# Layer 0 expert stage: odd tiles transposed by Vector 32×32 blocks instead of the Tensor engine, with the other stages moved two steps later

A Trainium2 kernel in raw Bass, reviewed for correctness before it was run.

## The reference

~~~python
import numpy as np
import jax
import jax.numpy as jnp
def _softmax(x, axis=-1):
    return jax.nn.softmax(x, axis=axis)
def _gelu(x):
    return jax.nn.gelu(x, approximate=True)
def _silu(x):
    return jax.nn.silu(x)
def _sigmoid(x):
    return jax.nn.sigmoid(x)
def _layernorm(x, axis=-1, eps=1e-05):
    m = jnp.mean(x, axis=axis, keepdims=True)
    v = jnp.var(x, axis=axis, keepdims=True)
    return (x - m) / jnp.sqrt(v + eps)
def _scatter_add(tgt, idx, src, axis=0):
    return tgt.at[idx].add(src)
def _segment_sum(src, seg, n):
    return jax.ops.segment_sum(src, seg, n)
kernel_name = 'mk_adaln_d2_jaxref_r4_f7faf7'
def setup_inputs(seed: int=0):
    np.random.seed(seed)
    _w = jnp.asarray
    def _L0_attn_setup():
        import jax, jax.numpy as jnp
        import numpy as np
        B, T, C = (4, 1024, 256)
        H = 16
        D = C // H
        EPS = 1e-06
        def _phi(x):
            return jax.nn.elu(x) + 1.0
        key = jax.random.key(seed)
        k1, k2, k3 = jax.random.split(key, 3)
        x = jax.random.normal(k1, (B, T, C), dtype=jnp.float32)
        Wqkv = jax.random.normal(k2, (3 * C, C), dtype=jnp.float32) * (1.0 / np.sqrt(C))
        Wproj = jax.random.normal(k3, (C, C), dtype=jnp.float32) * (1.0 / np.sqrt(C))
        bproj = jnp.zeros((C,), dtype=jnp.float32)
        return {'x': x, 'Wqkv': Wqkv, 'Wproj': Wproj, 'bproj': bproj}
    _L0_attn_in = _L0_attn_setup()
    def _L0_ffn_setup():
        import jax, jax.numpy as jnp
        import numpy as np
        E, D, F = (8, 256, 1024)
        B, S = (4, 512)
        def _layernorm(x, g, b, eps=1e-05):
            mu = jnp.mean(x, axis=-1, keepdims=True)
            var = jnp.var(x, axis=-1, keepdims=True)
            return (x - mu) * jax.lax.rsqrt(var + eps) * g + b
        key = jax.random.key(seed)
        ks = jax.random.split(key, 5)
        return {'input_features': jax.random.normal(ks[0], (B, S, D), jnp.float32), 'centroids': jax.random.normal(ks[1], (E, D), jnp.float32) * 0.1, 'ln_g': jnp.ones((E, D), jnp.float32), 'ln_b': jnp.zeros((E, D), jnp.float32), 'w1': jax.random.normal(ks[2], (E, F, D), jnp.float32) * (1.0 / np.sqrt(D).astype(np.float32)), 'b1': jnp.zeros((E, F), jnp.float32), 'w2': jax.random.normal(ks[3], (E, D, F), jnp.float32) * (1.0 / np.sqrt(F).astype(np.float32)), 'b2': jnp.zeros((E, D), jnp.float32)}
    _L0_ffn_in = _L0_ffn_setup()
    _L0_c = _w((lambda *s: np.random.randn(*s).astype(np.float32) * 0.05)(8, 256))
    _L0_wmod = _w((lambda *s: np.random.randn(*s).astype(np.float32) * 0.05)(256, 6 * 256) * 256 ** (-0.5))
    def _L1_attn_setup():
        import jax, jax.numpy as jnp
        import numpy as np
        import math
        B, S, DM, H = (4, 1024, 256, 16)
        HD = DM // H
        key = jax.random.key(seed)
        ks = jax.random.split(key, 5)
        def xavier(k, shape):
            bound = math.sqrt(6.0 / (shape[0] + shape[1]))
            return jax.random.uniform(k, shape, jnp.float32, -bound, bound)
        return {'x': jax.random.normal(ks[0], (B, S, DM), jnp.float32), 'Wq': xavier(ks[1], (DM, DM)), 'Wk': xavier(ks[2], (DM, DM)), 'Wv': xavier(ks[3], (DM, DM)), 'Wfc': xavier(ks[4], (DM, DM))}
    _L1_attn_in = _L1_attn_setup()
    def _L1_ffn_setup():
        import jax, jax.numpy as jnp
        import numpy as np
        key = jax.random.key(seed)
        k0, k1, k2, k3 = jax.random.split(key, 4)
        B, S, D, F, E = (8, 512, 256, 512, 8)
        x = jax.random.normal(k0, (B, S, D), dtype=jnp.float32)
        Wg = jax.random.normal(k1, (D, E), dtype=jnp.float32) * 0.02
        W1 = jax.random.normal(k2, (E, D, F), dtype=jnp.float32) * 0.02
        W2 = jax.random.normal(k3, (E, F, D), dtype=jnp.float32) * 0.02
        return {'x': x, 'Wg': Wg, 'W1': W1, 'W2': W2}
    _L1_ffn_in = _L1_ffn_setup()
    _L1_c = _w((lambda *s: np.random.randn(*s).astype(np.float32) * 0.05)(8, 256))
    _L1_wmod = _w((lambda *s: np.random.randn(*s).astype(np.float32) * 0.05)(256, 6 * 256) * 256 ** (-0.5))
    _d = {'L0_attn_x': _L0_attn_in['x'], 'L0_attn_Wqkv': _L0_attn_in['Wqkv'], 'L0_attn_Wproj': _L0_attn_in['Wproj'], 'L0_attn_bproj': _L0_attn_in['bproj'], 'L0_ffn_centroids': _L0_ffn_in['centroids'], 'L0_ffn_ln_g': _L0_ffn_in['ln_g'], 'L0_ffn_ln_b': _L0_ffn_in['ln_b'], 'L0_ffn_w1': _L0_ffn_in['w1'], 'L0_ffn_b1': _L0_ffn_in['b1'], 'L0_ffn_w2': _L0_ffn_in['w2'], 'L0_ffn_b2': _L0_ffn_in['b2'], 'L0_c': _L0_c, 'L0_wmod': _L0_wmod, 'L1_attn_Wq': _L1_attn_in['Wq'], 'L1_attn_Wk': _L1_attn_in['Wk'], 'L1_attn_Wv': _L1_attn_in['Wv'], 'L1_attn_Wfc': _L1_attn_in['Wfc'], 'L1_ffn_Wg': _L1_ffn_in['Wg'], 'L1_ffn_W1': _L1_ffn_in['W1'], 'L1_ffn_W2': _L1_ffn_in['W2'], 'L1_c': _L1_c, 'L1_wmod': _L1_wmod}
    _x0 = _d['L0_attn_x']
    _d['L0_attn_x'] = jax.random.normal(jax.random.fold_in(jax.random.key(seed), 1), (8, 512, 256), dtype=_x0.dtype)
    del _x0
    return _d
def reference(L0_attn_x, L0_attn_Wqkv, L0_attn_Wproj, L0_attn_bproj, L0_ffn_centroids, L0_ffn_ln_g, L0_ffn_ln_b, L0_ffn_w1, L0_ffn_b1, L0_ffn_w2, L0_ffn_b2, L0_c, L0_wmod, L1_attn_Wq, L1_attn_Wk, L1_attn_Wv, L1_attn_Wfc, L1_ffn_Wg, L1_ffn_W1, L1_ffn_W2, L1_c, L1_wmod):
    def _L0_attn_ref(x, Wqkv, Wproj, bproj):
        import jax, jax.numpy as jnp
        import numpy as np
        B, T, C = (4, 1024, 256)
        H = 16
        D = C // H
        EPS = 1e-06
        def _phi(x):
            return jax.nn.elu(x) + 1.0
        b, t, c = x.shape
        qkv = jnp.einsum('btc,ec->bte', x, Wqkv)
        qkv = qkv.reshape(b, t, 3, H, D)
        q, k, v = (qkv[:, :, 0], qkv[:, :, 1], qkv[:, :, 2])
        q = _phi(q)
        k = _phi(k)
        kv = jnp.einsum('bnhd,bnhm->bhdm', k, v)
        k_sum = k.sum(axis=1)
        out = jnp.einsum('bnhd,bhdm->bnhm', q, kv)
        normalizer = jnp.einsum('bnhd,bhd->bnh', q, k_sum) + EPS
        out = out / normalizer[..., None]
        out = out.reshape(b, t, c)
        out = jnp.einsum('btc,oc->bto', out, Wproj) + bproj
        return out
    def _L0_ffn_ref(input_features, centroids, ln_g, ln_b, w1, b1, w2, b2):
        import jax, jax.numpy as jnp
        import numpy as np
        E, D, F = (8, 256, 1024)
        B, S = (4, 512)
        def _layernorm(x, g, b, eps=1e-05):
            mu = jnp.mean(x, axis=-1, keepdims=True)
            var = jnp.var(x, axis=-1, keepdims=True)
            return (x - mu) * jax.lax.rsqrt(var + eps) * g + b
        Bf, Sf, Df = input_features.shape
        x = input_features.reshape(-1, Df)
        aff = x @ centroids.T
        assign = jnp.argmax(aff, axis=1)
        order = jnp.argsort(assign)
        xs = x[order]
        es = assign[order]
        alpha = jax.nn.sigmoid(jnp.take_along_axis(aff[order], es[:, None], axis=1))
        nE = centroids.shape[0]
        y = jnp.zeros_like(xs)
        for e in range(nE):
            h = _layernorm(xs, ln_g[e], ln_b[e])
            h = jax.nn.relu(h @ w1[e].T + b1[e])
            ye = xs + h @ w2[e].T + b2[e]
            y = y + jnp.where((es == e)[:, None], ye, 0.0)
        out_sorted = alpha * y + (1.0 - alpha) * xs
        inv = jnp.argsort(order)
        return out_sorted[inv].reshape(Bf, Sf, Df)
    def _L1_attn_ref(x, Wq, Wk, Wv, Wfc):
        import jax, jax.numpy as jnp
        import numpy as np
        import math
        B, S, DM, H = (4, 1024, 256, 16)
        HD = DM // H
        b, s, dm = x.shape
        h, hd = (H, dm // H)
        Q = (x @ Wq.T).reshape(b, s, h, hd)
        K = (x @ Wk.T).reshape(b, s, h, hd)
        V = (x @ Wv.T).reshape(b, s, h, hd)
        scores = jnp.einsum('bshd,bstd->bsht', Q, K) / math.sqrt(hd)
        attn = jax.nn.softmax(scores, axis=-1)
        out = jnp.einsum('bsht,bstd->bshd', attn, V).reshape(b, s, dm)
        return out @ Wfc.T
    def _L1_ffn_ref(x, Wg, W1, W2):
        import jax, jax.numpy as jnp
        import numpy as np
        B, S, D = x.shape
        E = Wg.shape[1]
        T = B * S
        cap = max(1, T // E)
        xt = x.reshape(T, D)
        logits = xt @ Wg
        probs = jax.nn.softmax(logits, axis=-1)
        pT = probs.T
        _, top_idx = jax.lax.top_k(pT, cap)
        sel = jnp.zeros((E, T), dtype=bool).at[jnp.arange(E)[:, None], top_idx].set(True)
        masked = jnp.where(sel, pT, -jnp.inf)
        assigned = sel.any(axis=0)
        tok2exp = jnp.where(assigned, jnp.argmax(masked, axis=0), jnp.argmax(pT, axis=0))
        weights = jnp.take_along_axis(probs, tok2exp[:, None], axis=1)[:, 0]
        out = jnp.zeros_like(xt)
        for e in range(E):
            gate = jnp.where(tok2exp == e, weights, 0.0)
            h = jax.nn.gelu(xt @ W1[e], approximate=False) @ W2[e]
            out = out + gate[:, None] * h
        return out.reshape(B, S, D)
    x = L0_attn_x
    mod = (_silu(L0_c) @ L0_wmod).reshape(L0_c.shape[0], 6, 1, -1)
    sa, ca, ga, sb, cb, gb = (mod[:, 0], mod[:, 1], mod[:, 2], mod[:, 3], mod[:, 4], mod[:, 5])
    ga = (2 * (ga >= 0) - 1) * jnp.maximum(jnp.abs(ga), 0.25)
    gb = (2 * (gb >= 0) - 1) * jnp.maximum(jnp.abs(gb), 0.25)
    h = _layernorm(x, axis=-1) * (1 + ca) + sa
    x = x + ga * _L0_attn_ref(h, L0_attn_Wqkv, L0_attn_Wproj, L0_attn_bproj)
    h = _layernorm(x, axis=-1) * (1 + cb) + sb
    x = x + gb * _L0_ffn_ref(h, L0_ffn_centroids, L0_ffn_ln_g, L0_ffn_ln_b, L0_ffn_w1, L0_ffn_b1, L0_ffn_w2, L0_ffn_b2)
    mod = (_silu(L1_c) @ L1_wmod).reshape(L1_c.shape[0], 6, 1, -1)
    sa, ca, ga, sb, cb, gb = (mod[:, 0], mod[:, 1], mod[:, 2], mod[:, 3], mod[:, 4], mod[:, 5])
    ga = (2 * (ga >= 0) - 1) * jnp.maximum(jnp.abs(ga), 0.25)
    gb = (2 * (gb >= 0) - 1) * jnp.maximum(jnp.abs(gb), 0.25)
    h = _layernorm(x, axis=-1) * (1 + ca) + sa
    x = x + ga * _L1_attn_ref(h, L1_attn_Wq, L1_attn_Wk, L1_attn_Wv, L1_attn_Wfc)
    h = _layernorm(x, axis=-1) * (1 + cb) + sb
    x = x + gb * _L1_ffn_ref(h, L1_ffn_Wg, L1_ffn_W1, L1_ffn_W2)
    return x
_drawn_inputs = setup_inputs
def setup_inputs(seed=0):
    import zlib
    import numpy as np
    out = dict(_drawn_inputs(seed))
    spreads = {'L0_attn_bproj': (0.0, 0.1),
     'L0_ffn_ln_g': (1.0, 0.2),
     'L0_ffn_ln_b': (0.0, 0.536),
     'L0_ffn_b1': (0.0, 0.53),
     'L0_ffn_b2': (0.0, 0.372)}
    factors = {'L1_ffn_Wg': 8.0, 'L1_ffn_W1': 8.0, 'L1_ffn_W2': 8.0}
    for name, (base, spread) in spreads.items():
        noise = np.random.default_rng([zlib.crc32(name.encode()), seed]).standard_normal(out[name].shape)
        drawn = base * np.exp(spread * noise) if base else spread * noise
        out[name] = jnp.asarray(drawn.astype(out[name].dtype))
    for name, factor in factors.items():
        out[name] = (out[name] * factor).astype(out[name].dtype)
    return out
~~~

## The kernel before

This version passed the check below.

Parts that the change does not touch are left out, as marked.

~~~python
from contextlib import ExitStack
import numpy as np
import concourse.bass as bass
from concourse import mybir
ALU = mybir.AluOpType
ACT = mybir.ActivationFunctionType
AX = mybir.AxisListType
F32 = mybir.dt.float32
I32 = mybir.dt.int32
U32 = mybir.dt.uint32
P = 128
B, S, D = 8, 512, 256
T = B * S
NT = T // P
TB = S // P
C = D // P
H, HD = 16, 16
E = 8
F0, F1 = 1024, 512
NTILE = NT + E - 1
CAP = T // E
DEEP = 6
LN_EPS = 1e-5
ATT_EPS = 1e-6
PROB_BITS = 30
SA, CA, GA, SB_, CB, GB = range(6)
def constants():
# ... lines 28 to 32 left out
    iota_e = np.tile(np.arange(E) - E, (P, 1))
    restart = np.tile((np.arange(E * NT) % NT != 0), (P, 1))
    count = np.tile(np.arange(P), (P, 1))
    tile_at = np.tile(np.arange(NTILE) * P, (P, 1))
# ... lines 37 to 40 left out
N_CONST = 4 * P + E + E * NT + 2 * H + P + NTILE + NT + P
def two_layer_kernel(nc, a):
    ctx = ExitStack()
    with ctx:
        def sbuf(name, cols, dt=F32):
            return ctx.enter_context(nc.sbuf_tensor(name, [P, cols], dt))
        def sem(name):
            return ctx.enter_context(nc.semaphore(name))
# ... lines 49 to 69 left out
        psall = ctx.enter_context(nc.psum_tensor("psall", [P, 8 * 512], F32))
# ... lines 71 to 96 left out
        mod_d = nc.dram_tensor("mod_rows", [B, 2 * 6 * D], F32).ap()
        fin_d = [nc.dram_tensor(f"ffn_rows{l}", [T + 1, 3 * D], F32).ap() for l in range(2)]
        nx_d = nc.dram_tensor("attn_rows", [T, 2 * D], F32).ap()
# ... lines 100 to 189 left out
        PH = P // HD
        PW = P + PH
# ... lines 192 to 208 left out
        AFTER_STAT, AFTER_N, AFTER_QKV, AFTER_O, AFTER_H = range(5)
# ... lines 210 to 277 left out
        def attn0_vector(eng):
# ... lines 279 to 291 left out
            def gather_moments(which):
                st_, mv_, _ = stat_sets[which - 1]
                ch.sync()
                for k in range(TB):
                    last = eng.bn_aggr(mv_[:, 2 * k:2 * k + 2], st_[:, 6 * k:6 * k + 6])
                last.then_inc(ev[f"mv{which}"], 1)
            def stats_x(b):
                eng.wait_ge(s_x if b else s_x0, 16)
                wait_some(eng, ev["n"], b)
                moments(1, [x3[:, b * TB + k, :] for k in range(TB)])
# ... lines 302 to 315 left out
            def phi_k(k):
                def stage(b):
                    eng.wait_ge(ev["ek"], b * TB + (k + 1))
                    eng.scalar_tensor_tensor(fk3[:, k, :], fk3[:, k, :], 1.0, ps[k % 2][:, 0:D], ALU.min, ALU.add).then_inc(ev["phik"], 1)
                return stage
            def mask_kv(b):
                eng.wait_ge(ev["kvo"], b + 1)
# ... lines 323 to 364 left out
            def stats_h(b):
                eng.wait_ge(ev["h"], b * 2 + 2)
                moments(3, [h3[:, k, :] for k in range(TB)])
                gather_moments(3)
            def norm_rows(b):
                _, mv_, rs_ = stat_sets[2]
                eng.wait_ge(ev["rs3"], b + 1)
# ... lines 372 to 420 left out
            batch_steps([(AFTER_O, divide), (AFTER_H, norm_h), (AFTER_N, turn_mean_x), (AFTER_N, first_mods), (AFTER_QKV, phi_q), (AFTER_QKV, second_mods),
                         (AFTER_QKV, phi_k(0)), (AFTER_QKV, phi_k(1)), (AFTER_H, stats_h), (AFTER_O, add_attention), (AFTER_O, stats_sum),
                         (AFTER_QKV, phi_k(2)), (AFTER_O, gather_sum), (AFTER_QKV, phi_k(3)), (AFTER_H, norm_rows), (AFTER_QKV, mask_kv),
                         (AFTER_STAT, stats_x)],
                        [(AFTER_O, last_steps)])
        def attn0_gpsimd(eng):
# ... lines 427 to 439 left out
            def add_h(b):
                late = b >= B - 2
                if late:
                    eng.wait_ge(ev["h"], 2 * b + 2)
                    eng.wait_ge(ev["gx"], b)
                else:
                    eng.wait_ge(ev["n2"], b + 1)
                    eng.wait_ge(ev["hTT"], b + 1)
                gated = n3 if late else h3
                eng.tensor_tensor(gated, h_rows(b), bc_mid(modbc[:, b, 3, :], TB), ALU.mult).then_inc(ev["gh"], 1)
                eng.wait_ge(ev["gh"], b + 1)
# ... lines 451 to 453 left out
        def attn0_scalar(eng):
# ... lines 455 to 458 left out
            def rstd_of(which, seen):
                _, mv_, rs_ = stat_sets[which - 1]
                def stage(b):
                    eng.wait_ge(ev[f"mv{which}"], seen(b))
                    var = mv_.rearrange("p (k s) -> p k s", s=2)[:, :, 1]
                    ch_ln.do(eng.activation(rs_, var, ACT.Ln, bias=eps_t[:, :]))
                    eng.activation(rs_, rs_, ACT.Exp, scale=-0.5).then_inc(ev[f"rs{which}"], 1)
                return stage
            def first_mods(b):
                if b == 0:
# ... lines 469 to 494 left out
            def keep_kv(k):
                def stage(b):
                    eng.wait_ge(ev["kv"], b * TB + (k + 1))
                    if k == 0:
# ... lines 499 to 502 left out
                    eng.activation(ps[k % 2][:, 0:D], ps[k % 2][:, 0:D], ACT.Relu).then_inc(ev["ek"], 1)
                return stage
            def copy_oT(b):
                eng.wait_ge(ev["oT"], b + 1)
# ... lines 507 to 509 left out
            def copy_hT(b):
                eng.wait_ge(ev["hTT"], b + 1)
                if b >= B - 2:
                    eng.wait_ge(ev["aff"], scored(b - 1))
                    eng.activation(fq, psall[:, 0:2 * 512], ACT.Copy).then_inc(ev["hTc"], 1)
                else:
                    eng.wait_ge(ev["pr"], b + 2)
                    eng.activation(o0T.rearrange("p c n -> p (c n)"), psall[:, 4 * 512:6 * 512], ACT.Copy).then_inc(ev["hTc"], 1)
            def keep_scores(b):
                eng.wait_ge(ev["aff"], scored(b))
                scores = ps[0][:, P:2 * P].rearrange("p (k n) -> p k n", k=TB)[:, :, 0:E] if b < B - 2 else ps[0][:, 0:TB * E].rearrange("p (k n) -> p k n", k=TB)
                eng.activation(key3[:, b * TB:(b + 1) * TB, :], scores, ACT.Copy).then_inc(ev["key"], 1)
            def keep_turned_scores(b):
# ... lines 523 to 570 left out
        def attn0_tensor(eng):
# ... lines 572 to 590 left out
            def kv_proj(tiles):
                def stage(b):
                    for k in tiles:
                        if k >= 2:
                            eng.wait_ge(ev["phik"], b * TB + (k - 1))
                        elif k == 0:
                            wait_some(eng, ev["key"], b - 2)
                        for c in range(C):
                            last = eng.matmul(ps[k % 2][:, :], h0T[:, c, k * P:(k + 1) * P], wqkv[:, c, D:3 * D], start=c == 0, stop=c == C - 1)
                        last.then_inc(ev["kv"], 1)
                return stage
            def kv_sum(b):
                eng.wait_ge(ev["phiq"], b + 1)
# ... lines 604 to 610 left out
            def attend(b):
# ... lines 612 to 618 left out
                last.then_inc(ev["att"], 1)
            def turn(src, at, b, ready, done, parts=1):
                for k in range(TB):
                    if k % (TB // parts) == 0:
                        eng.wait_ge(ev[ready], b * parts + (k * parts // TB + 1))
                    for c in range(C):
                        last = eng.transpose(ps[at + c][:, k * P:(k + 1) * P], src[:, k, c * P:(c + 1) * P], ident)
                last.then_inc(ev[done], 1)
            def turn_n(b):
# ... lines 628 to 633 left out
            def turn_h(b):
                if b >= B - 2:
                    eng.wait_ge(ev["key"], b)
                    turn(h3, 0, b, "h", "hTT", 2)
                else:
                    eng.wait_ge(ev["pa"], b + 2)
                    turn(h3, 4, b, "h", "hTT", 2)
# ... lines 641 to 648 left out
            def score(b):
# ... lines 650 to 656 left out
                for k in range(TB):
                    for c in range(C):
                        last = eng.matmul(ps[0][:, k * E:(k + 1) * E], (fq3 if b >= B - 2 else o0T)[:, c, k * P:(k + 1) * P], cent[:, c, :], start=c == 0, stop=c == C - 1)
                last.then_inc(ev["aff"], 1)
            def turn_scores(b):
# ... lines 662 to 703 left out
            batch_steps([(AFTER_QKV, q_proj), (AFTER_QKV, second_mods), (AFTER_H + 1, turn_scores), (AFTER_O, turn_o), (AFTER_QKV, kv_proj((0, 1))), (AFTER_O, project),
                         (AFTER_QKV, kv_proj((2, 3))), (AFTER_H, turn_h), (AFTER_N, turn_n), (AFTER_QKV, kv_sum), (AFTER_H, score), (AFTER_QKV, attend)],
                        [(AFTER_H + 1, turn_scores), (AFTER_O, last_steps)])
        cv = Carve(vs)
        onehot, eqx, rank = (cv(NT * E) for _ in range(3))
        cv = Carve(extra)
        incl, tmp = cv(NT * E), cv(NT * E)
        cmp = vs[:, NT * E:NT * E + (NTILE + 1) * E]
        cv = Carve(proj_bias)
        mx, amin, texp_f = cv(NT), cv(NT), cv(NTILE + 1)
# ... lines 714 to 717 left out
        held = cr(NT * 2 * NTILE).rearrange("p (t n w) -> p t n w", n=NTILE, w=2)
        assert cr.at <= NT * D - NT * P
        cr.at = NT * D - NT * P
        low_hot = cr(NT * P).rearrange("p (t n) -> p t n", n=P)
        cv = Carve(whi)
        ODD, EVEN = (1, 3, 5, 7), (2, 4, 6)
        N_ODD, N_CAND = len(ODD), len(ODD) + len(EVEN) + 1
# ... lines 725 to 731 left out
        ROUNDS = PROB_BITS // 3
        LIFT = 2.0 ** 64
        LOW_PART = 4
# ... lines 735 to 764 left out
        def invert_dve(eng, ch, layer):
# ... lines 766 to 769 left out
            for n in range(0, NT, NT // LOW_PART):
                part = slice(n, n + NT // LOW_PART)
                if layer == 0 and n >= NT // 2:
                    eng.wait_ge(s_fin, 16 * (2 + 2 * (B - 2 + (2 if n > NT // 2 else 1))))
                ch.put(eng.tensor_tensor(tile_hot[:, part], bc_last(base_f[:, part], NTILE), bc_mid(tile_at, NT // LOW_PART), ALU.is_equal))
                eng.tensor_tensor(low_hot[:, part, :], bc_mid(count, NT // LOW_PART), bc_last(low_f[:, part], P), ALU.is_equal)
# ... lines 776 to 788 left out
        def keep_tokens(eng, ch):
            pairs = ps[2][:, 0:2 * NTILE].rearrange("p (n w) -> p n w", w=2)
            ch.put(eng.tensor_copy(slot_w[:, :], pairs[:, :, 1]))
            eng.tensor_scalar(tok_i[:, :], pairs[:, :, 0], float(T), None, ALU.add).then_inc(p_tok, 1)
            ch.sync()
        p_one, p_pre, p_exp, p_low, p_inv, p_tok = (sem("p_" + n) for n in "one pre exp low inv tok".split())
        cx = Carve(x)
        cx.at = DEEP * 3 * D
        wqkv1 = cx(C * 3 * D).rearrange("p (c n) -> p c n", c=C)
        b2bc = cx(E * D).rearrange("p (e d) -> p e d", e=E)
        cr = Carve(vs)
        cr.at = 3 * NT * E
        g0T = cr(C * E).rearrange("p (c e) -> p c e", c=C)
        be0T = cr(C * E).rearrange("p (c e) -> p c e", c=C)
        b1T = cr(F0 // P * E).rearrange("p (f e) -> p f e", e=E)
        def plan0_sync(eng):
            eng.wait_ge(ev["aff"], scored(B - 1))
            load_w2(eng, 3)
            load_w2(eng, 5, 3)
            eng.wait_ge(s_fin, 16 * (2 + 2 * B))
            eng.dma_start(g0T, a["ln_gT"]).then_inc(s_bias, 16)
            eng.dma_start(be0T, a["ln_bT"]).then_inc(s_bias, 16)
            eng.dma_start(b1T, a["b1T"]).then_inc(s_bias, 16)
            eng.dma_start(b2bc, a["b2"].unsqueeze(0).broadcast_to([P, E, D])).then_inc(s_bias, 16)
        def plan0_vector(eng):
            ch = dve["chain"]
            eng.wait_ge(ev["key"], B)
            choose(eng, ch).then_inc(p_one, 1)
            turn_mean(eng, B)
            ch.put(eng.tensor_copy(tw3[:, :, 0], token_less_all))
            eng.wait_ge(p_exp, 1)
            ch.do(eng.tensor_scalar(weight, weight, 1.0, None, ALU.add))
            ch.do(eng.reciprocal(weight, weight))
            place(eng, ch, 0)
            eng.wait_ge(s_fin, 16 * (2 + 2 * (B - 2)))
            invert_dve(eng, ch, 0)
            eng.wait_ge(p_inv, 1)
            keep_tokens(eng, ch)
        def plan0_tensor(eng):
            hold_clock(eng, 8)
            eng.wait_ge(p_one, 1)
            prefix_pe(eng, onehot, p_pre)
            hold_clock(eng, 30)
            invert_pe(eng, 0).then_inc(p_inv, 1)
        s_in = [sem(f"s_in{i}") for i in range(DEEP)]
        class Tile:
            def __init__(self, i, at):
                self.j, self.par, self.pairs = i * DEEP + at, at % 2, i * (DEEP // 2) + at // 2
                self.slot, self.rounds = at % DEEP, i + at // DEEP
                self.static = isinstance(i, int)
            def after(self, n):
                return not self.static or self.j >= n
        def pipeline(eng, stages, head, count=NTILE):
            def step(i, at):
                for lag, stage in stages:
                    if not isinstance(i, int) or 0 <= at - lag < count:
                        stage(Tile(i, at - lag))
            for at in range(head):
                step(0, at)
            turns = (count - head) // DEEP
            with eng.Fori(0, turns) as i:
                for k in range(DEEP):
                    step(i, head + k)
            for at in range(head + DEEP * turns, count + max(lag for lag, _ in stages)):
                step(0, at)
        def expert_stage(layer, tag, cv, cx, src_d, dst_d, rounds_before, w_up, w_down, nf, prep_in, hidden_act, bias_row, waits):
            normed = bias_row is not None
            wide = 2 * D if normed else D
            xin = [cx(3 * D) for _ in range(DEEP)]
            inT = [cv(D) for _ in range(2)]
            w_now = cv(C * nf * P).rearrange("p (c n) -> p c n", c=C)
            hidT = [cv(nf * P) for _ in range(2)]
            fout = [cv(wide) for _ in range(2)]
            ln = [(small[:, o:o + 6], small[:, o + 6:o + 8], small[:, o + 8:o + 9]) for o in (0, 9)]
            nbank = nf * P // 512
            names = "tin inT w half up act dn y sum" + (" b bs mv ln rs out" if normed else "")
            e_ = {n: sem(f"{tag}_{n}") for n in names.split()}
            s_st = [sem(f"{tag}_st{i}") for i in range(2)]
            b_in, b_up, b_dn = ps[0], [ps[1:1 + nbank], ps[3:3 + nbank]], ps[5:7]
            head = 7
            def expert_of(eng, t):
                return eng.value_load(tile_expert[0:1, bass.ds(t.j, 1)], min_val=0, max_val=E - 1)
            def on_sync(eng):
                eng.wait_ge(p_tok, layer + 1)
                eng.wait_ge(e_["tin"], 3)
                waits(eng, "sync")
                for par in range(2):
                    eng.wait_ge(s_st[par], 16 * ((NTILE + 1 - par) // 2))
            def on_gpsimd(eng):
                eng.wait_ge(p_tok, layer + 1)
                def fetch_rows(j):
                    wait_some(eng, e_["sum"], j - DEEP + 1)
                    eng.indirect_dma_start(xin[j % DEEP], None, src_d, bass.IndirectOffsetOnAxis(tok_i[:, j:j + 1].bitcast(U32), 0),
                                           bounds_check=T, oob_is_err=False).then_inc(s_in[j % DEEP], 16)
                def put_rows(j):
                    eng.wait_ge(e_["out" if normed else "sum"], j + 1)
                    eng.indirect_dma_start(dst_d, bass.IndirectOffsetOnAxis(tok_i[:, j:j + 1].bitcast(U32), 0), fout[j % 2], None,
                                           bounds_check=T - 1, oob_is_err=False).then_inc(s_st[j % 2], 16)
                for s in range(NTILE + DEEP):
                    if s < NTILE:
                        fetch_rows(s)
                    if s >= DEEP:
                        put_rows(s - DEEP)
            def on_tensor(eng):
                waits(eng, "tensor")
                hold_clock(eng, 25)
                eng.wait_ge(p_tok, layer + 1)
                def turn_in(t):
                    eng.wait_ge(s_in[t.slot], (t.rounds + 1 + rounds_before[t.slot]) * 16)
                    if t.after(1):
                        eng.wait_ge(e_["inT"], t.j)
                    for c in range(C):
                        last = eng.transpose(b_in[:, c * P:(c + 1) * P], xin[t.slot][:, c * P:(c + 1) * P], ident)
                    last.then_inc(e_["tin"], 1)
                def up(t):
                    eng.wait_ge(e_["inT"], t.j + 1)
                    eng.wait_ge(e_["w"], t.j + (2 if t.after(1) else 1))
                    if t.after(2):
                        eng.wait_ge(e_["act"], t.j - 1)
                    for f in range(nf):
                        if t.static and t.j == 1 and f == nf // 2:
                            eng.wait_ge(e_["w"], 3)
                        for c in range(C):
                            last = eng.matmul(b_up[t.par][f // 4][:, (f % 4) * P:(f % 4 + 1) * P], w_now[:, c, f * P:(f + 1) * P],
                                              inT[t.par][:, c * P:(c + 1) * P], start=c == 0, stop=c == C - 1)
                        if t.static and t.j == 0 and f == nf // 2 - 1:
                            last.then_inc(e_["half"], 1)
                    last.then_inc(e_["up"], 1)
                def down(t):
                    e = expert_of(eng, t)
                    eng.wait_ge(e_["act"], t.j + 1)
                    if not t.after(1):
                        waits(eng, "down")
                    if t.after(2):
                        eng.wait_ge(e_["sum"], t.j - 1)
                    for f in range(nf):
                        last = eng.matmul(b_dn[t.par][:, 0:D], hidT[t.par][:, f * P:(f + 1) * P],
                                          w_down[:, bass.ds(e, 1), f, :].rearrange("p o n -> p (o n)"),
                                          start=f == 0, stop=f == nf - 1)
                    last.then_inc(e_["dn"], 1)
                pipeline(eng, [(0, turn_in), (1, up), (2, down)], head)
            def on_scalar(eng):
                eng.wait_ge(p_tok, layer + 1)
                waits(eng, "scalar")
                def act_in(t):
                    e = expert_of(eng, t)
                    eng.wait_ge(e_["tin"], t.j + 1)
                    if t.after(2):
                        eng.wait_ge(e_["up"], t.j - 1)
                    settle(eng)
                    prep_in(eng, e, inT[t.par], b_in).then_inc(e_["inT"], 1)
                def act_hidden(t):
                    e = expert_of(eng, t)
                    eng.wait_ge(e_["up"], t.j + 1)
                    if t.after(2):
                        eng.wait_ge(e_["dn"], t.j - 1)
                    settle(eng)
                    hidden_act(eng, e, hidT[t.par], b_up[t.par]).then_inc(e_["act"], 1)
                def rstd(t):
                    _, mv_, rs_ = ln[t.par]
                    eng.wait_ge(e_["mv"], t.j + 1)
                    eng.activation(rs_, mv_[:, 1:2], ACT.Ln, bias=eps_t[:, :]).then_inc(e_["ln"], 1)
                    eng.wait_ge(e_["ln"], t.j + 1)
                    eng.activation(rs_, rs_, ACT.Exp, scale=-0.5).then_inc(e_["rs"], 1)
                pipeline(eng, ([(3, rstd)] if normed else []) + [(0, act_in), (1, act_hidden)], head)
            def on_vector(eng):
                waits(eng, "vector")
                def fetch_weights(t):
                    e = expert_of(eng, t)
                    if t.static and t.j == 1:
                        eng.wait_ge(e_["half"], 1)
                        settle(eng)
                        first = slice(0, nf * P // 2)
                        eng.tensor_copy(w_now[:, :, first], w_up[:, bass.ds(e, 1)].rearrange("p o c n -> p (o c) n")[:, :, first]).then_inc(e_["w"], 1)
                    if t.after(1):
                        eng.wait_ge(e_["up"], t.j)
                    settle(eng)
                    w_of_e = w_up[:, bass.ds(e, 1)].rearrange("p o c n -> p (o c) n")
                    part = slice(nf * P // 2 if t.static and t.j == 1 else 0, nf * P)
                    eng.tensor_copy(w_now[:, :, part], w_of_e[:, :, part]).then_inc(e_["w"], 1)
                def out_rows(t):
                    total = fout[t.par][:, wide - D:wide]
                    ffn = b_dn[t.par][:, 0:D]
                    if normed:
                        e = expert_of(eng, t)
                    eng.wait_ge(e_["dn"], t.j + 1)
                    eng.wait_ge(s_in[t.slot], (t.rounds + 1 + rounds_before[t.slot]) * 16)
                    if t.after(2):
                        eng.wait_ge(s_st[t.par], t.pairs * 16)
                    settle(eng)
                    if normed:
                        eng.tensor_tensor(total, ffn, bias_row(e), ALU.add).then_inc(e_["b"], 1)
                        eng.wait_ge(e_["b"], t.j + 1)
                        settle(eng)
                        ffn = total
                    eng.scalar_tensor_tensor(total, ffn, slot_w[:, bass.ds(t.j, 1)], xin[t.slot][:, 2 * D:], ALU.mult, ALU.mult).then_inc(e_["y"], 1)
                    eng.wait_ge(e_["y"], t.j + 1)
                    eng.tensor_tensor(total, total, xin[t.slot][:, D:2 * D], ALU.add).then_inc(e_["sum"], 1)
                    if normed:
                        st_, mv_, _ = ln[t.par]
                        eng.wait_ge(e_["sum"], t.j + 1)
                        settle(eng)
                        eng.bn_stats(st_, total).then_inc(e_["bs"], 1)
                        eng.wait_ge(e_["bs"], t.j + 1)
                        settle(eng)
                        eng.bn_aggr(mv_, st_).then_inc(e_["mv"], 1)
                def norm_rows(t):
                    _, mv_, rs_ = ln[t.par]
                    eng.wait_ge(e_["rs"], t.j + 1)
                    eng.tensor_scalar(fout[t.par][:, 0:D], fout[t.par][:, D:2 * D], mv_[:, 0:1], rs_, ALU.subtract, ALU.mult).then_inc(e_["out"], 1)
                pipeline(eng, [(0, fetch_weights)] + ([(3, norm_rows)] if normed else []) + [(2, out_rows)], head)
            return on_sync, on_gpsimd, on_tensor, on_scalar, on_vector
        cv = Carve(rows)
        def waits0(eng, who):
            if who == "sync":
                eng.dma_start(wqkv1, a["wqkv1"]).then_inc(s_wa, 16)
                for k in range(TB):
                    eng.dma_start(wfc[k * 32:(k + 1) * 32].rearrange("r j n -> r (j n)"), a["wfc"]).then_inc(s_wa, 16)
                eng.dma_start(wg, a["wg"]).then_inc(s_wa, 16)
            elif who in ("vector", "scalar"):
                eng.wait_ge(s_bias, 64)
                if who == "vector":
                    eng.wait_ge(s_w1, 16)
            elif who == "down":
                eng.wait_ge(s_w2, 16 * W2_LOADS)
        def prep0(eng, e, dst, bank):
            for c in range(C):
                last = eng.activation(dst[:, c * P:(c + 1) * P], bank[:, c * P:(c + 1) * P], ACT.Identity,
                                      scale=g0T[:, c, bass.ds(e, 1)], bias=be0T[:, c, bass.ds(e, 1)])
            return last
        def relu0(eng, e, dst, banks):
            for f in range(F0 // P):
                last = eng.activation(dst[:, f * P:(f + 1) * P], banks[f // 4][:, (f % 4) * P:(f % 4 + 1) * P], ACT.Relu,
                                      bias=b1T[:, f, bass.ds(e, 1)])
            return last
        def bias0(e):
            return b2bc[:, bass.ds(e, 1), :].rearrange("p o d -> p (o d)")
        w_at = Carve(rows)
        w_at.at = 2 * D + C * F0 + 2 * F0 + 2 * 2 * D
        wfc = w_at(H // 2 * D).rearrange("p (j n) -> p j n", j=H // 2)
        wg = w_at(C * E).rearrange("p (c e) -> p c e", c=C)
        f0_sync, f0_gpsimd, f0_tensor, f0_scalar, f0_vector = expert_stage(0, "f0", cv, Carve(x), fin_d[0], nx_d, [0] * DEEP, wlo[:, :].rearrange("p (e c n) -> p e c n", e=E, c=C),
                     whi[:, :].rearrange("p (e f n) -> p e f n", e=E, n=D), F0 // P, prep0, relu0, bias0, waits0)
        GR = P // 8
        QD = 32
        HH = H // 2
        VW = 2 * HD
        cv = Carve(whi)
        zqk = [cv(P * H).rearrange("p (t h) -> p t h", h=H) for _ in range(2)]
        zk = [cv(P * H).rearrange("p (t h) -> p t h", h=H) for _ in range(2)]
        ebd = [cv(GR * P).rearrange("p (g n) -> p g n", g=GR) for _ in range(2)]
        sc = [cv(GR * 32).rearrange("p (g n) -> p g n", n=32) for _ in range(3)]
        oT = cv(HH * P).rearrange("p (j t) -> p j t", j=HH)
        h1 = [rows[:, i * D:(i + 1) * D] for i in range(2 + TB)]
        yb = cv(TB * D).rearrange("p (k d) -> p k d", d=D)
        cw = Carve(wlo)
# ... lines 1045 to 1054 left out
        FIRST_LAST = NT - TB
        LAST = range(FIRST_LAST, NT)
        def one_of(two_and_last, t):
            return two_and_last[t % 2 if t < FIRST_LAST else 2 + t - FIRST_LAST]
        b_s = psall[:, 0:4 * 512].rearrange("p (g n) -> p g n", g=GR)
        b_y = [ps[k][:, 0:D] for k in range(TB)]
# ... lines 1061 to 1065 left out
        v_d = nc.dram_tensor("v_turn", [NT, P, D], F32).ap()
        LAG_N, LAG_V, LAG_VST, LAG_QK, LAG_VLD, LAG_S = 2, 3, 4, 6, 7, 10
        LAG_MX, LAG_EX, LAG_ET, LAG_PV, LAG_Y = 11, 12, 13, 14, 15
        LAG_XLD, LAG_ROW, LAG_X, LAG_H = 14, 16, 19, 20
        def tile_steps(stages, project_steps=None):
            for s in range(NT + LAG_Y):
                for lag, stage in project_steps if project_steps and (s - LAG_Y) % TB == TB - 1 else stages:
                    if 0 <= s - lag < NT:
                        stage(s - lag)
        def done_by(t, lag, other, steps_ago=0):
            return min(max(t + lag - other - steps_ago + 1, 0), NT)
# ... lines 1077 to 1086 left out
        with nc.Block() as block:
# ... lines 1088 to 1165 left out
            def _(eng):
# ... lines 1167 to 1198 left out
                def stats_sum(t):
                    eng.wait_ge(c_["xa"], t + 1)
                    ln = one_of(ln2, t)
                    ch.do(eng.bn_stats(ln[0], xr[t // TB % 3][:, t % TB, :]))
                    eng.bn_aggr(ln[1], ln[0]).then_inc(c_["mv2"], 1)
                def norm2(t):
                    m3 = mod3[t // TB % 2]
                    h, (_, mean, rstd) = one_of(h1, t), one_of(ln2, t)
                    eng.wait_ge(c_["rs2"], t + 1)
                    if t < FIRST_LAST:
                        wait_some(eng, c_["tH"], t - 1)
                        wait_some(eng, s_hst[t % 2], t // 2, 16)
                    ch.do(eng.scalar_tensor_tensor(h, xr[t // TB % 3][:, t % TB, :], mean[:, 0:1], m3[:, 1, :], ALU.subtract, ALU.mult))
                    eng.scalar_tensor_tensor(h, h, rstd, m3[:, 2, :], ALU.mult, ALU.add).then_inc(c_["h"], 1)
                tile_steps([(LAG_H, norm2), (LAG_ET, turn_exp), (LAG_X, stats_sum), (LAG_MX, max_scores), (LAG_EX, sum_exp),
                            (LAG_Y, gate_attention)])
# ... lines 1215 to 1221 left out
            def _(eng):
# ... lines 1223 to 1226 left out
                def rstd2(t):
                    ln = one_of(ln2, t)
                    if t < FIRST_LAST:
                        wait_some(eng, c_["h"], t - 1)
                    eng.wait_ge(c_["mv2"], t + 1)
                    eng.activation(ln[2], ln[1][:, 1:2], ACT.Ln, bias=eps_t[:, :]).then_inc(s_l, 1)
                    eng.wait_ge(s_l, t + 1)
                    eng.activation(ln[2], ln[2], ACT.Exp, scale=-0.5).then_inc(c_["rs2"], 1)
                def shift_h(t):
                    b, k = t // TB, t % TB
# ... lines 1237 to 1252 left out
                def compact(quads, done):
                    def stage(t):
                        eng.wait_ge(c_["ss"], t + 1)
                        wait_some(eng, c_["et"], t - 2)
# ... lines 1257 to 1259 left out
                        if done:
                            last.then_inc(c_["comp"], 1)
                    return stage
                def exps(t):
                    eng.wait_ge(c_["sub"], t + 1)
# ... lines 1265 to 1294 left out
            def _(eng):
# ... lines 1296 to 1326 left out
                def project(t):
                    if t % TB == TB - 1:
                        eng.wait_ge(c_["oT"], t + 1)
                        wait_some(eng, c_["comp"], done_by(t, LAG_Y, LAG_S, 1))
                        for j in range(HH):
                            for k in range(TB):
                                at = slice(k * QD, (k + 1) * QD)
                                last = eng.matmul(b_y[k], oT[at, j, :], wfc[at, j, :], start=j == 0, stop=j == HH - 1)
                        last.then_inc(c_["y"], 1)
                def turn_h(t):
# ... lines 1337 to 1343 left out
                def weigh(t):
# ... lines 1345 to 1349 left out
                    for g in range(4):
                        for half in range(2):
                            for k in range(TB):
                                cell = (k * GR + 4 * p + g) * VW
                                v_at = slice(cell, cell + VW) if half else slice(cell + HD, cell + HD + VW)
                                e8 = ebd[t % 2][:, 4 * k + g, :].rearrange("p (t h) -> p t h", h=H)
                                last = eng.matmul(b_pv[k * QD:(k + 1) * QD, g * 8 * HH:(g + 1) * 8 * HH], vp[b % 3][:, v_at],
# ... lines 1357 to 1365 left out
                def scores(t):
# ... lines 1367 to 1371 left out
                    for g in range(4):
                        for k in range(TB):
                            at, tok = slice(k * QD, k * QD + HD), slice(32 * p + 8 * g, 32 * p + 8 * g + 8)
                            last = eng.matmul(b_s[:, 4 * k + g, :], zqk[b % 2][at, tok, :].rearrange("p t h -> p (t h)"),
                                              zk[b % 2][at, tok, :].rearrange("p t h -> p (t h)"), start=True, stop=True)
                    last.then_inc(c_["ss"], 1)
                b_unread = ps[7][:, D:D + P]
# ... lines 1379 to 1404 left out
        f1_sync, f1_gpsimd, f1_tensor, f1_scalar, f1_vector = expert_stage(1, "f1", Carve(rows), Carve(x), fin_d[1], a["out"],
                     [(NTILE - slot + DEEP - 1) // DEEP for slot in range(DEEP)], wlo[:, 0:8192].rearrange("p (e c n) -> p e c n", e=E, c=C),
                     wlo[:, 8192:16384].rearrange("p (e f n) -> p e f n", e=E, n=D), F1 // P, prep1, gelu1, None, waits1)
        q_key, q_cand, q_odd, q_thr, q_mark, q_act, q_pe = (
            sem("q_" + n) for n in "key cand odd thr mark act pe".split())
        def act_did(what, i=0):
            return {"exp": 1, "keyE": 2, "under": 3 + 2 * i, "even": 4 + 2 * i}[what]
# ... lines 1412 to 1415 left out
        with nc.Block() as block:
# ... lines 1417 to 1493 left out
            def _(eng):
# ... lines 1495 to 1499 left out
                for i in range(ROUNDS):
                    eng.matmul(ps[i % 2][:, 0:N_CAND], same_e, bias_of, start=True, stop=False)
                    hold_clock(eng, 7 if i else 11)
                    eng.wait_ge(q_odd, i + 1)
                    eng.wait_ge(q_act, act_did("even", i))
# ... lines 1505 to 1522 left out
def kernel(L0_attn_x, L0_attn_Wqkv, L0_attn_Wproj, L0_attn_bproj, L0_ffn_centroids, L0_ffn_ln_g, L0_ffn_ln_b,
# ... lines 1524 to 1527 left out
    def k_major(w):
        w = np.asarray(w)
        w = w.reshape(*w.shape[:-2], w.shape[-2] // P, P, w.shape[-1])
        return np.ascontiguousarray(np.moveaxis(w, -2, 0))
    def turned(w):
        return np.swapaxes(np.asarray(w), -1, -2)
    def by_head(wq, wk):
        return np.concatenate([turned(w).reshape(D, H, HD) for w in (wq, wk)], 2).reshape(D, 2 * D)
    arrays = {
        "x": np.asarray(L0_attn_x).reshape(T, D),
        "wqkv0": k_major(turned(L0_attn_Wqkv)),
        "wproj0": k_major(turned(L0_attn_Wproj)),
        "bproj": np.asarray(L0_attn_bproj),
        "cent": k_major(turned(L0_ffn_centroids)),
        "ln_gT": k_major(turned(L0_ffn_ln_g)),
        "ln_bT": k_major(turned(L0_ffn_ln_b)),
        "w1": k_major(turned(L0_ffn_w1)).reshape(P, -1),
        "b1T": k_major(turned(L0_ffn_b1)),
        "w2": k_major(turned(L0_ffn_w2)).reshape(P, -1),
        "b2": np.asarray(L0_ffn_b2),
        "cT": np.stack([k_major(turned(L0_c)), k_major(turned(L1_c))], 1).reshape(P, -1),
        "wmod": np.stack([k_major(L0_wmod), k_major(L1_wmod)], 1),
        "wqkv1": np.concatenate([k_major(w) for w in (by_head(L1_attn_Wq, L1_attn_Wk), turned(L1_attn_Wv))], 2),
        "wfc": turned(L1_attn_Wfc).reshape(2, H // 2, HD, D).transpose(0, 2, 1, 3).reshape(2 * HD, -1),
        "wg": k_major(L1_ffn_Wg),
# ... lines 1553 to 1558 left out
    for name, arr in arrays.items():
        arr = np.ascontiguousarray(arr)
        feed["in_" + name] = arr
        aps[name] = nc.dram_tensor("in_" + name, arr.shape, mybir.dt.from_np(arr.dtype), kind="ExternalInput").ap()
    aps["out"] = nc.dram_tensor("out", [T, D], F32, kind="ExternalOutput").ap()
# ... lines 1564 to 1567 left out
~~~

## The change

In the layer 0 expert pipeline, every odd tile from tile 3 on has its gathered rows transposed on the Vector engine, as sixteen 32-partition block transposes spread over two steps. This takes half of the input transposes off the Tensor engine and off the single PSUM bank `b_in`. The results go to three rotating SBUF buffers carved from planning scratch that is no longer needed, and a new semaphore `tb` hands them to the Scalar engine. All other stages run two steps later (`ahead = 2`) so that the blocks are ready in time; layer 1 keeps its old schedule.

~~~diff
--- before.py
+++ after.py
@@ -833,12 +833,14 @@
         s_in = [sem(f"s_in{i}") for i in range(DEEP)]
         class Tile:
             def __init__(self, i, at):
                 self.j, self.par, self.pairs = i * DEEP + at, at % 2, i * (DEEP // 2) + at // 2
-                self.slot, self.rounds = at % DEEP, i + at // DEEP
+                self.slot, self.rounds, self.odd_slot = at % DEEP, i + at // DEEP, at // 2 % 3
                 self.static = isinstance(i, int)
             def after(self, n):
                 return not self.static or self.j >= n
+            def by_blocks(self):
+                return self.par == 1 and self.after(3)
         def pipeline(eng, stages, head, count=NTILE):
             def step(i, at):
                 for lag, stage in stages:
                     if not isinstance(i, int) or 0 <= at - lag < count:
@@ -853,16 +855,18 @@
                 step(0, at)
         def expert_stage(layer, tag, cv, cx, src_d, dst_d, rounds_before, w_up, w_down, nf, prep_in, hidden_act, bias_row, waits):
             normed = bias_row is not None
             wide = 2 * D if normed else D
+            turned = [vs[:, i * D:(i + 1) * D] for i in range(2)] + [extra[:, 0:D]]
+            ahead = 2 if normed else 0
             xin = [cx(3 * D) for _ in range(DEEP)]
             inT = [cv(D) for _ in range(2)]
             w_now = cv(C * nf * P).rearrange("p (c n) -> p c n", c=C)
             hidT = [cv(nf * P) for _ in range(2)]
             fout = [cv(wide) for _ in range(2)]
             ln = [(small[:, o:o + 6], small[:, o + 6:o + 8], small[:, o + 8:o + 9]) for o in (0, 9)]
             nbank = nf * P // 512
-            names = "tin inT w half up act dn y sum" + (" b bs mv ln rs out" if normed else "")
+            names = "tin inT w half up act dn y sum" + (" tb b bs mv ln rs out" if normed else "")
             e_ = {n: sem(f"{tag}_{n}") for n in names.split()}
             s_st = [sem(f"{tag}_st{i}") for i in range(2)]
             b_in, b_up, b_dn = ps[0], [ps[1:1 + nbank], ps[3:3 + nbank]], ps[5:7]
             head = 7
@@ -893,11 +897,13 @@
                 waits(eng, "tensor")
                 hold_clock(eng, 25)
                 eng.wait_ge(p_tok, layer + 1)
                 def turn_in(t):
+                    if normed and t.by_blocks():
+                        return
                     eng.wait_ge(s_in[t.slot], (t.rounds + 1 + rounds_before[t.slot]) * 16)
                     if t.after(1):
-                        eng.wait_ge(e_["inT"], t.j)
+                        eng.wait_ge(e_["inT"], t.j - 1 if normed and t.after(3) else t.j)
                     for c in range(C):
                         last = eng.transpose(b_in[:, c * P:(c + 1) * P], xin[t.slot][:, c * P:(c + 1) * P], ident)
                     last.then_inc(e_["tin"], 1)
                 def up(t):
@@ -925,19 +931,25 @@
                         last = eng.matmul(b_dn[t.par][:, 0:D], hidT[t.par][:, f * P:(f + 1) * P],
                                           w_down[:, bass.ds(e, 1), f, :].rearrange("p o n -> p (o n)"),
                                           start=f == 0, stop=f == nf - 1)
                     last.then_inc(e_["dn"], 1)
-                pipeline(eng, [(0, turn_in), (1, up), (2, down)], head)
+                pipeline(eng, [(ahead, turn_in), (ahead + 1, up), (ahead + 2, down)], head)
             def on_scalar(eng):
                 eng.wait_ge(p_tok, layer + 1)
                 waits(eng, "scalar")
                 def act_in(t):
                     e = expert_of(eng, t)
-                    eng.wait_ge(e_["tin"], t.j + 1)
+                    blocks_in = normed and t.by_blocks()
+                    if blocks_in:
+                        eng.wait_ge(e_["tb"], t.pairs)
+                    elif normed and t.after(2):
+                        eng.wait_ge(e_["tin"], t.pairs + 2)
+                    else:
+                        eng.wait_ge(e_["tin"], t.j + 1)
                     if t.after(2):
                         eng.wait_ge(e_["up"], t.j - 1)
                     settle(eng)
-                    prep_in(eng, e, inT[t.par], b_in).then_inc(e_["inT"], 1)
+                    prep_in(eng, e, inT[t.par], turned[t.odd_slot] if blocks_in else b_in).then_inc(e_["inT"], 1)
                 def act_hidden(t):
                     e = expert_of(eng, t)
                     eng.wait_ge(e_["up"], t.j + 1)
                     if t.after(2):
@@ -949,11 +961,27 @@
                     eng.wait_ge(e_["mv"], t.j + 1)
                     eng.activation(rs_, mv_[:, 1:2], ACT.Ln, bias=eps_t[:, :]).then_inc(e_["ln"], 1)
                     eng.wait_ge(e_["ln"], t.j + 1)
                     eng.activation(rs_, rs_, ACT.Exp, scale=-0.5).then_inc(e_["rs"], 1)
-                pipeline(eng, ([(3, rstd)] if normed else []) + [(0, act_in), (1, act_hidden)], head)
+                pipeline(eng, ([(ahead + 3, rstd)] if normed else []) + [(ahead, act_in), (ahead + 1, act_hidden)], head)
             def on_vector(eng):
                 waits(eng, "vector")
+                def turn_blocks(half):
+                    def stage(t):
+                        if not t.by_blocks():
+                            return
+                        if half == 0:
+                            eng.wait_ge(s_in[t.slot], (t.rounds + 1 + rounds_before[t.slot]) * 16)
+                            if t.after(7):
+                                eng.wait_ge(e_["inT"], t.j - 5)
+                        to = turned[t.odd_slot].rearrange("p (c i t) -> p c i t", c=C, i=4)
+                        rows_in = xin[t.slot][:, 0:D].rearrange("p (c q d) -> p c q d", c=C, q=4)
+                        for i in (2 * half, 2 * half + 1):
+                            for q in range(4):
+                                last = eng.transpose(to[32 * q:32 * q + 32, :, i, :], rows_in[32 * i:32 * i + 32, :, q, :])
+                        if half:
+                            last.then_inc(e_["tb"], 1)
+                    return stage
                 def fetch_weights(t):
                     e = expert_of(eng, t)
                     if t.static and t.j == 1:
                         eng.wait_ge(e_["half"], 1)
@@ -995,9 +1023,12 @@
                 def norm_rows(t):
                     _, mv_, rs_ = ln[t.par]
                     eng.wait_ge(e_["rs"], t.j + 1)
                     eng.tensor_scalar(fout[t.par][:, 0:D], fout[t.par][:, D:2 * D], mv_[:, 0:1], rs_, ALU.subtract, ALU.mult).then_inc(e_["out"], 1)
-                pipeline(eng, [(0, fetch_weights)] + ([(3, norm_rows)] if normed else []) + [(2, out_rows)], head)
+                if normed:
+                    pipeline(eng, [(ahead, fetch_weights), (0, turn_blocks(0)), (1, turn_blocks(1)), (ahead + 3, norm_rows), (ahead + 2, out_rows)], head)
+                else:
+                    pipeline(eng, [(0, fetch_weights), (2, out_rows)], head)
             return on_sync, on_gpsimd, on_tensor, on_scalar, on_vector
         cv = Carve(rows)
         def waits0(eng, who):
             if who == "sync":
~~~

## The check

The check is the build for the chip, then a run in the instruction-level simulator with its race detector on. The run must end, and the outputs must be finite and agree with the reference within bounds. The ways it can end:

A. it passes
B. a data race: two accesses to the same memory (SBUF, PSUM or DRAM) that nothing orders, a PSUM bank conflict among them
C. a semaphore race: a wait that different increments can meet, or an increment or clear that is not ordered with a wait and can change what the wait sees
D. deadlock or hang: instructions wait on each other for ever, whether the build finds the cycle, the simulator stops, or the run times out
E. NaN or inf turns up in an output or on the way
F. wrong values: finite, but they differ from the reference by more than the check allows
G. a read of memory that was never written or still holds another tile's data, or an access out of bounds
H. the build refuses the kernel: no space, an operand or instruction that the hardware rules do not allow, or a check of the builder such as low-precision accumulation
I. the chip stops the program with an error

## The review, before the run

**Layout.** The destination is `to[32*q:32*q+32, :, i, :]` and the source is `rows_in[32*i:32*i+32, :, q, :]`, both [32, 2, 32]. Block by block this gives `to[32q+d, c, i, t] = xin[32i+t, c*128+32q+d]`. Column `c*128+32i+t` is the layout that the Tensor transpose leaves in `b_in`, so `prep0` can slice either one. The Trainium skill, page "VectorE: DVE Perf Modes", says that Vector transposes independent 32×32 blocks; that is the operation used here. Each instruction covers 32 partitions starting on a quadrant boundary.

**Slots.** `odd_slot = at // 2 % 3` does not depend on `i`, because six tiles are three pairs. Tiles 3, 5, 7, 9, 11 take slots 1, 2, 0, 1, 2. Tile j overwrites tile j-6's slot after `wait_ge(e_["inT"], t.j - 5)`, meaning `act_in(j-6)` is done. Tiles 3 and 5 have no earlier tile in their slots.

**`tb`.** There is one increment per block tile: 18 of them, for tiles 3 to 37. The wait is `t.pairs`, which is 1 for tile 3 and 18 for tile 37. Only the last transpose of half 1 increments, and the Vector queue is in order.

**`tin`.** The increments come from tiles 0, 1, 2, 4, 6 and so on. `t.pairs + 2` gives 3, 4, 5 for tiles 2, 4, 6. Tiles 0 and 1 keep `t.j + 1`. The sync engine's `wait_ge(e_["tin"], 3)` still means tile 2.

**`b_in`.** Tile 4 waits for `inT` ≥ 3, so tile 2's read is over. Tile 3 never touches the bank. Tile 2 still waits for `inT` ≥ 2.

**Loop boundaries.** The head is 7 steps, then five turns of six, then static steps from 37. The lowest loop tile is 7 for half 0, 6 for half 1, 5 for `turn_in`, `act_in` and `fetch_weights`, 3 for `out_rows` and 2 for `rstd` and `norm_rows`. Every `after(n)` that is taken as true in the loop therefore holds. The special cases for tiles 0 and 1 stay in the static head.

**Deadlock.** At Vector step s, `turn_blocks(0)` waits for the fetch of tile s. That fetch needs `sum` ≥ s-5, which `out_rows(s-6)` gives at step s-2. It also sits behind `put_rows(s-7)`, which needs `norm_rows(s-7)`, also at step s-2. `act_in(s-2)` needs half 1 from Vector step s-1. `norm_rows(s-5)` needs `rstd`, first in Scalar step s, which needs `out_rows(s-5)` from step s-1. `out_rows(s-4)` needs the store of tile s-6, whose `norm_rows` ran at s-1. Every edge points backwards.

**`xin` reuse.** The refill waits on `sum` of the same tile, which Vector raises after its transposes.

**Scratch.** `turned` is `vs[:, 0:512]` and `extra[:, 0:256]`: the old `onehot`, `eqx`, part of `cmp`, and `incl`. `g0T`, `be0T` and `b1T` start at column 768. `prefix_pe` reads `onehot` before the plan finishes, and `p_inv` and `p_tok` follow. The last Scalar read, tile 37, precedes `dn` of tile 38 through `inT`, `up` and `act`. Later instructions on sync wait for all `s_st`.

**Layer 1.** `ahead` is 0, every new branch is guarded by `normed`, and the Vector stage list is the old one.

**Least trusted.** The block transpose call deserves the least trust: a three-dimensional pattern, with source and destination in different quadrants and a register-valued wait just before it. The builder might refuse that form, though nothing in the rules given forbids it. Second is hidden code that might use `vs` or `extra` during the stage; the visible carving shows none in the columns of `turned`.

A 0.79, B 0.06, C 0.01, D 0.03, E 0.01, F 0.03, G 0.01, H 0.05, I 0.01.

Forecast: A

## The result

The version passed the check. It also gave the right result on a Trainium2 chip.

## An earlier try

An earlier version of this change failed with a data race:

~~~text
PsumBankConflict: PSUM bank conflict (core 0): PE WRITE(psall) and the earlier Activation READ(psall) both use PSUM bank 0, partitions 0-31, and nothing orders them: the earlier instruction is Activation instruction #277 and engine PE is only synchronized with Activation instructions through #275. Two engines may not access one 2048-byte PSUM bank within the same 32-partition quadrant at the same time, reads included and whether or not their bytes overlap (here partitions 0-127 on Activation and 0-127 on PE): the bank is one single-ported RAM per partition and the hardware does not arbitrate. On trn2 the NEFF runs to completion and NRT reports TRAINIUM_NC_ERROR_TYPE_PSUM_COLLISION (NRT_EXEC_COMPLETED_WITH_ERR, code 1004), a colliding read can return corrupted data and a colliding Activation or DVE write is mostly dropped; measured for every pairing of a PE write, an Activation read or write and a DVE read or write in one block, clean across quadrants and across banks. Order the two with a semaphore wait, or put them on different banks. (neuron-cc's scheduler fences such pairs, in a pass concourse does not run; Tile serializes the accesses to each PSUM bank.)
[cut]
~~~

From that version to this one:

~~~diff
--- before.py
+++ after.py
@@ -896,19 +896,19 @@
             def on_tensor(eng):
                 waits(eng, "tensor")
                 hold_clock(eng, 25)
                 eng.wait_ge(p_tok, layer + 1)
                 def turn_in(t):
                     if normed and t.by_blocks():
                         return
                     eng.wait_ge(s_in[t.slot], (t.rounds + 1 + rounds_before[t.slot]) * 16)
                     if t.after(1):
-                        eng.wait_ge(e_["inT"], t.j - 1 if normed and t.after(2) else t.j)
+                        eng.wait_ge(e_["inT"], t.j - 1 if normed and t.after(3) else t.j)
                     for c in range(C):
                         last = eng.transpose(b_in[:, c * P:(c + 1) * P], xin[t.slot][:, c * P:(c + 1) * P], ident)
                     last.then_inc(e_["tin"], 1)
                 def up(t):
                     eng.wait_ge(e_["inT"], t.j + 1)
                     eng.wait_ge(e_["w"], t.j + (2 if t.after(1) else 1))
                     if t.after(2):
                         eng.wait_ge(e_["act"], t.j - 1)
                     for f in range(nf):
~~~

## Which parts matter

Each of these was run through the same check:

- the change without its part at lines 935 to 939 (from `eng.wait_ge(e_["tin"], t.j + 1)`) of the kernel before: deadlocked ("DeadlockException: Deadlock detected! / simulate(): machine quiescent with 5 timeline(s) still parked — deadlock: /   core 0 I-137: parked on SemWait { wait: SyncWait { sync_type: semaphore, id: 185, ant_name: Some("f0_st0"), wait_mode: sem_ge_imm, wait_value: Some(320), wait_reg: None }, receive_overhead_ns: 0 }")
- the change without its part at lines 953 to 999 (from `pipeline(eng, ([(3, rstd)] if normed else []) + [(0, act_in), (1, act_`) of the kernel before: deadlocked ("DeadlockException: Deadlock detected! / simulate(): machine quiescent with 5 timeline(s) still parked — deadlock: /   core 0 I-137: parked on SemWait { wait: SyncWait { sync_type: semaphore, id: 185, ant_name: Some("f0_st0"), wait_mode: sem_ge_imm, wait_value: Some(320), wait_reg: None }, receive_overhead_ns: 0 }")

## Why

**Tile 2 at the bank `b_in`.** This bank is `ps[0]`, written by `turn_in` on Tensor and read by `prep0` on Scalar. Tiles 0, 1, 2, 4, 6, … use it, because `by_blocks` needs `self.par == 1 and self.after(3)`. From tile 4 on, the previous user is tile j-2, whose read is over at `inT` = j-1. For tile 2 the previous user is tile 1, whose read is over only at `inT` = 2.

The line `t.j - 1 if normed and t.after(3) else t.j` gives both. The earlier try had `t.after(2)`, and the two forms differ for tile 2 alone. There tile 2 waited for `inT` ≥ 1, which covers tile 0's read but not tile 1's. The tool reported a Tensor write against an unordered Activation read in PSUM bank 0. Moving that one threshold is the whole difference to the version that passes.

**Counts of `tin`.** Odd tiles from 3 on no longer raise it. The even tiles' wait, `t.pairs + 2`, gives 3 for tile 2, 4 for tile 4 and 21 for tile 38. The increments are 3 from tiles 0 to 2 and 18 from tiles 4 to 38, so 21 in all.

The run without lines 935 to 939 keeps `t.j + 1` for every tile and deadlocks. Counted out:
- `act_in(3)` passes on tile 4's increment, the fourth.
- On Scalar, `act_in(4)` in step 6 waits for `tin` ≥ 5.
- On Tensor, `up(4)` in step 7 waits for `inT` ≥ 5, which `act_in(4)` would raise.
- The fifth `tin` comes from `turn_in(6)` in Tensor step 8, behind `up(4)`.

So Scalar and Tensor wait for each other. The printed wait on `f0_st0` for 320 is the Sync engine's closing wait, 16 × 20. It is a consequence and does not name the cycle.

**The producer of `tb`.** Only `turn_blocks(1)` raises it, once per block tile: 18 times for tiles 3 to 37. `act_in` waits for `t.pairs`, 1 to 18. Without lines 953 to 999 nothing raises `tb`, while `act_in(3)` still waits for 1. That is a missing producer, and the run deadlocked. It also took away the Scalar and Vector lag shifts, so it does not show whether the shift alone is needed.

**Turned buffers.** `odd_slot` is `at // 2 % 3`; a turn of six tiles holds three odd ones, so it does not depend on `i`. Tile 9 reuses tile 3's buffer after `wait_ge(e_["inT"], t.j - 5)`, which is 4 and means `act_in(3)` is done. Vector's own order covers it too: in step 9 `fetch_weights(7)` comes first and waits for `up` ≥ 7, and `up(6)` waited for `inT` ≥ 7.

**Rows in `xin`.** The refill waits on `sum`. `out_rows` of a tile comes after `dn`, which follows `up`, `inT` and `tb` of the same tile, so both halves of the block transpose are complete.

**Layout.** `to[32q+d, c, i, t] = xin[32i+t, 128c+32q+d]` is the order that the Tensor transpose leaves in `b_in`, so `prep0` slices either source alike. Swapping `i` and `q` on one side would permute blocks (not run).

**Not settled.** No run isolates the three-way rotation, the `after(7)` guard, the choice of scratch columns or `ahead = 2`. They rest on reading and on the clean pass. Whether the change is faster is not shown.

## On a chip

This version gave the right result on a Trainium2 chip, and that run is the evidence for the block transposes on hardware. Beyond it, by the Trainium skill's page "PSUM — Partial Sum Buffer" the chip does not arbitrate when two engines overlap in a bank. The code's waits, more than one correct run, are therefore what keep `b_in` safe under other timings.

## The review in hindsight

The forecast was right. The step that decided it is the pair "Tile 4 waits for `inT` ≥ 3, so tile 2's read is over" and "Tile 2 still waits for `inT` ≥ 2." That is exactly where the earlier try failed: with `after(2)` the second sentence would have been false. The `tin` count, "`t.pairs + 2` gives 3, 4, 5 for tiles 2, 4, 6", covers what the first left-out run broke, and the `tb` count covers the second.

One flaw is real but small. The deadlock paragraph ends "Every edge points backwards" after listing edges among Vector, Scalar and the gather queue. The Tensor edges (`up` on `inT` and `w`, `down` on `act` and `sum`, `act_in` on `up`) are not placed in step order there. The first left-out run deadlocks through just such an edge, `up(4)` on `inT`. In this version those edges do point backwards, so the conclusion stands.

The place named as least trusted, the form of the block transpose call, gave no trouble in the build or on the chip.

## What to carry to other kernels

When some tiles of a pipeline leave a shared PSUM bank for another path, list who really uses the bank before each tile, and work out the wait for the first tiles by hand. The steady formula j-1 was right from tile 4 on and a race at tile 2. Recount every semaphore that the diverted tiles no longer raise, and change its waits together with its increments. A deadlock message may show only a closing wait, so find the cycle by placing both engines' waits in code order.
